# A change to a kernel

A Trainium2 kernel in raw Bass. Each change is traced through the code before it is run; then its result is given, and at the end why.

## The inputs

From the reference program:

~~~python
kernel_name = 'mk_recurrent_d1_jaxref_r8_d7aa6b'
~~~

The reference program's inputs, by name, type and shape:

~~~text
L0_attn_x: float32 [16, 512, 128]
L0_attn_conv_w: float32 [128, 1, 4]
L0_attn_conv_b: float32 [128]
L0_attn_W_r: float32 [128, 128]
L0_attn_b_r: float32 [128]
L0_attn_W_i: float32 [128, 128]
L0_attn_b_i: float32 [128]
L0_attn_log_a: float32 [128]
L0_attn_W_out: float32 [128, 128]
L0_attn_gamma: float32 [128]
L0_ffn_wqkv: float32 [2, 128, 1536]
L0_ffn_q_scale: float32 [2, 64]
L0_ffn_k_scale: float32 [2, 64]
L0_ffn_wo: float32 [2, 512, 128]
L0_ffn_ln_g: float32 [2, 128]
L0_ffn_ln_b: float32 [2, 128]
L0_ffn_w1: float32 [2, 128, 682]
L0_ffn_b1: float32 [2, 682]
L0_ffn_w2: float32 [2, 341, 128]
L0_ffn_b2: float32 [2, 128]
~~~

## The kernel

This version passes the check below. Parts that the changes do not touch are left out, as marked.

~~~python
from contextlib import ExitStack
import numpy as np
import concourse.bass as bass
from concourse import mybir
F32 = mybir.dt.float32
BF16 = mybir.dt.bfloat16
F32R = mybir.dt.float32r
ALU = mybir.AluOpType
ACT = mybir.ActivationFunctionType
AX = mybir.AxisListType.X
NB, L, D = 16, 512, 128
TPB = L // 128
NT = NB * TPB
DEPTH, HEADS, DH, WIN = 2, 8, 64, 64
INNER = HEADS * DH
HID = 341
CH = [(0, 128), (128, 128), (256, 85)]
LN_EPS = 1e-5
RMS_EPS = 1e-6
LN2 = 0.6931471805599453
class Queue:
    def __init__(self, sem):
        self.sem, self.items, self.count, self.seen, self.last = sem, [], 0, {}, None
    def wait(self, *toks):
        for t in toks:
            if t is not None and self.seen.get(id(t[0]), 0) < t[1]:
                self.seen[id(t[0])] = t[1]
                self.items.append(lambda e, t=t: e.wait_ge(t[0], t[1]))
    def put(self, ins):
        self.items.append(ins)
    def run(self, ins, *waits):
        self.wait(*waits)
        self.count += 1
        self.last = (self.sem, self.count)
        self.items.append(lambda e: ins(e).then_inc(self.sem, 1))
        return self.last
    def emit(self, e):
        for i in self.items:
            i(e)
class Dma:
    def __init__(self, sem):
        self.sem, self.count = sem, 0
    def start(self, q, out, in_, *waits):
        q.wait(*waits)
        self.count += 16
        q.put(lambda e: e.dma_start(out, in_).then_inc(self.sem, 16))
        return (self.sem, self.count)
def mm(out, lhsT, rhs, start=True, stop=True):
    return lambda e: e.matmul(out, lhsT, rhs, start=start, stop=stop, skip_group_check=True)
def tr(out, in_, ident):
    return lambda e: e.transpose(out, in_, ident)
def act(out, in_, f, **kw):
    return lambda e: e.activation(out, in_, f, **kw)
def tt(out, a, b, op):
    return lambda e: e.tensor_tensor(out, a, b, op)
def ts(out, a, s1, s2, op0, op1=None):
    if op1 is None:
        return lambda e: e.tensor_scalar(out, a, s1, None, op0)
    return lambda e: e.tensor_scalar(out, a, s1, s2, op0, op1)
def stt(out, a, s, b, op0, op1):
    return lambda e: e.scalar_tensor_tensor(out, a, s, b, op0, op1)
def cp(out, a):
    return lambda e: e.tensor_copy(out, a)
def zero(out, v=0.0):
    return lambda e: e.memset(out, v)
def program(nc, d, out):
    ctx = ExitStack()
    with ctx:
        def sb(name, shape, dt=F32):
            return ctx.enter_context(nc.sbuf_tensor(name, shape, dt))
        def sem(name):
            return ctx.enter_context(nc.semaphore(name))
        pe, sc, ve, po, sp = (Queue(sem(n)) for n in ("s_pe", "s_act", "s_dve", "s_pool", "s_sp"))
        X = sb("X", [128, NB * L])
        A = sb("A", [128, NB * L])
        B = sb("B", [128, NB * L])
        wqkv = sb("wqkv", [128, 2, 3 * INNER], F32R)
        wo = sb("wo", [128, DEPTH, 4, 128])
        w1 = sb("w1", [128, DEPTH, 2 * HID])
        w2 = sb("w2", [128, DEPTH, 3, 128])
        wr = sb("wr", [128, 3, 128])
        tabl = sb("tabl", [128, 2, TPB, 2, DH])
        cols = sb("cols", [128, 32])
        gam = sb("gam", [128, 128])
        idf = sb("idf", [128, 128])
        idb = sb("idb", [128, 128], BF16)
        avg = sb("avg", [128, 128])
# ... lines 88 to 96 left out
        nm = sb("nm", [128, 8])
        den = sb("den", [128, 8])
        rden = sb("rden", [128, 8])
        side = sb("side", [128, 3, L])
        ps = ctx.enter_context(nc.psum_tensor("ps", [128, 8, 512], F32))
        CB, BR, BI, LA, CW = (cols[:, i:i + 1] for i in range(5))
        cw = [cols[:, 4 + j:5 + j] for j in range(4)]
        def lcol(l, j):
            return cols[:, 8 + 9 * l + j:9 + 9 * l + j]
        one, eps_ln, eps_rms, ln2x8, mln2 = (cst[:, i:i + 1] for i in range(5))
        ld = Dma(sem("s_ld"))
        lw = Dma(sem("s_lw"))
        lt = Dma(sem("s_tab"))
        lq = Dma(sem("s_qks"))
        ring = [Dma(sem(f"s_x{i}")) for i in range(2)]
        xd = d["x"].rearrange("b (t p) d -> b p t d", p=128)
        od = out.rearrange("b (t p) d -> b p t d", p=128)
        def load_x(b, buf, *waits):
            return ring[b % 2].start(sp, buf.rearrange("p (t d) -> p t d", t=TPB), xd[b], *waits)
        xr = [side[:, 0, :], side[:, 1, :]]
        xnb = side[:, 2, :]
        xtok = {0: load_x(0, xr[0])}
        for t_, n in ((cols, "cols"), (idf, "idf")):
            small = ld.start(sp, t_[:], d[n])
        xtok[1] = load_x(1, xr[1])
        wraw = B[:, 0:3 * INNER]
        wq0 = lq.start(sp, wraw, d["wqkv"][:, 0, :])
        for t_, n in ((idb, "idb"), (mask, "mask"), (avg, "avg"), (wo, "wo"),
                      (w1, "w1"), (w2, "w2"), (wr, "wr")):
            big = lw.start(sp, t_[:], d[n])
        big = lw.start(sp, gam[:], d["gamma"].partition_broadcast(128))
        for i, v in enumerate((1.0, LN_EPS, RMS_EPS, 8 * LN2, -LN2)):
            ve.run(zero(cst[:, i:i + 1], v))
            consts = ve.last
        def split(hi, lo, x, ehi, elo, *waits, whi=()):
            k = ehi.run(act(hi, x, ACT.Copy) if ehi is sc else cp(hi, x), *waits, *whi)
            return k, elo.run(tt(lo, x, hi.bitcast(F32), ALU.subtract), k, *waits)
        def barrier():
            toks = [q.last for q in (pe, sc, ve, po) if q.last]
            for q in (pe, sc, ve, po, sp):
                q.wait(*toks)
        ATTN = "natural_log_exp_and_others"
        sc.put(lambda e: e.preload_act_table_set(ATTN))
        sc.wait(consts)
        ax, ez, u, dd, lnu, ru, half, nx, mx = (ab[:, i:i + 1] for i in range(9))
        hbr, hbi = ab[:, 9:10], ab[:, 10:11]
        k = ve.run(ts(nx, LA, -1.0, None, ALU.mult), small)
        k = ve.run(tt(ax, LA, nx, ALU.max), k)
        k = sc.run(act(ez, ax, ACT.Exp, scale=-1.0), k)
        k = ve.run(ts(u, ez, 1.0, None, ALU.add), k)
        k2 = sc.run(act(lnu, u, ACT.Ln), k)
        k = ve.run(ts(dd, u, -1.0, None, ALU.add), k)
        k = ve.run(tt(dd, ez, dd, ALU.subtract), k)
        ve.run(ts(mx, nx, 0.0, None, ALU.max))
        k = ve.run(lambda e: e.reciprocal(ru, u), k)
        k = ve.run(stt(dd, dd, ru, lnu, ALU.mult, ALU.add), k, k2)
        k = ve.run(tt(dd, dd, mx, ALU.add), k)
        decay = ve.run(ts(half, dd, -4.0, None, ALU.mult), k)
        ve.run(ts(hbr, BR, 0.5, None, ALU.mult))
        ve.run(ts(hbi, BI, 0.5, None, ALU.mult))
        ghalf = ve.run(ts(gam[:], gam[:], 0.5, None, ALU.mult), big)
        F = {}
        def ln_stats(b):
            xb = xr[b % 2].rearrange("p (t d) -> p t d", t=TPB)
            ve.wait(xtok[b])
            for t in range(TPB):
                k = ve.run(lambda e, t=t: e.bn_stats(st[:, t, :], xb[:, t, :]))
            ve.wait(k, F.get(("ln", b - 1)), F.get(("nrm", b - 1)))
            for t in range(TPB):
                k = ve.run(lambda e, t=t: e.bn_aggr(mv[:, t, :], st[:, t, :]))
            F["st", b] = k
        def ln_root(b):
            k = sc.run(act(rst[:], mv[:, :, 1], ACT.Ln, bias=eps_ln), F["st", b], F.get(("nrm", b - 1)))
            F["ln", b] = sc.run(act(rst[:], rst[:], ACT.Exp, scale=-0.5), k)
        def ln_apply(b):
            xb = xr[b % 2].rearrange("p (t d) -> p t d", t=TPB)
            ve.wait(F["ln", b], F.get(("tx", b - 1)))
            for t in range(TPB):
                k = ve.run(ts(xnb[:, t * 128:(t + 1) * 128], xb[:, t, :], mv[:, t, 0:1], rst[:, t:t + 1],
                              ALU.subtract, ALU.mult))
            F["nrm", b] = k
            if b + 2 < NB:
                xtok[b + 2] = load_x(b + 2, xr[b % 2], k)
        def ln_turn(b, bank, *waits):
            pe.wait(F["nrm", b], small, *waits)
            for t in range(TPB):
                k = pe.run(tr(ps[:, bank, t * 128:(t + 1) * 128], xnb[:, t * 128:(t + 1) * 128], idf[:]))
            F["tx", b] = k
            F["lnbank", b] = bank
        def ln_keep(b):
            F["x", b] = sc.run(act(X[:, b * L:(b + 1) * L], ps[:, F["lnbank", b], :], ACT.Copy), F["tx", b])
            return F["x", b]
# ... lines 189 to 196 left out
        wk = [side[:, 0, :], side[:, 1, :]]
        def rec_decay(b):
            r, w = B[:, b * L:(b + 1) * L], wk[b % 2]
            F["a", b] = sc.run(act(r, r, ACT.Exp, scale=half, bias=half), decay)
        def rec_a2(b):
            r, w = B[:, b * L:(b + 1) * L], wk[b % 2]
            F["a2", b] = po.run(tt(w, r, r, ALU.mult), F["a", b], F.get(("in", b - 2)), F.get(("sum", b - 2)))
        def rec_root(b):
            w = wk[b % 2]
            F["a2n", b] = ve.run(ts(w, w, 1.0, -1.0, ALU.min, ALU.mult), F["a2", b])
        def rec_root2(b):
            w = wk[b % 2]
            k = sc.run(act(w, w, ACT.Ln, bias=one), F["a2n", b])
            F["rt", b] = sc.run(act(w, w, ACT.Exp, scale=0.5, bias=mln2), k)
        def rec_input(b):
            a = A[:, b * L:(b + 1) * L]
            F["in", b] = po.run(tt(a, a, wk[b % 2], ALU.mult), F["rt", b])
        def rec_scan(b):
            a, r = A[:, b * L:(b + 1) * L], B[:, b * L:(b + 1) * L]
            F["hs", b] = ve.run(lambda e: e.tensor_tensor_scan(a, r, a, 0.0, ALU.mult, ALU.add), F["in", b])
        def rec_out(b, bank, *waits):
            a = A[:, b * L:(b + 1) * L]
            pe.wait(F["hs", b], *waits)
            for t in range(TPB):
                k = pe.run(mm(ps[:, bank, t * 128:(t + 1) * 128], a[:, t * 128:(t + 1) * 128], wr[:, 2, :]))
            F["mmo", b], F["obank", b] = k, bank
        def rec_keep(b):
            F["out", b] = sc.run(act(A[:, b * L:(b + 1) * L], ps[:, F["obank", b], :], ACT.Copy), F["mmo", b])
            return F["out", b]
        def rec_square(b):
            F["sqo", b] = sc.run(act(xnb, A[:, b * L:(b + 1) * L], ACT.Square), F["out", b], F.get(("sum", b - 1)))
        def rec_sum(b):
            k = ve.run(lambda e: e.tensor_reduce(ro[:], xnb.rearrange("p (t d) -> p t d", t=TPB), AX, ALU.add),
                       F["sqo", b], F.get(("s", b - 1)))
            F["sum", b] = k
        def rec_rms(b):
            k = sc.run(act(ro[:], ro[:], ACT.Ln, scale=1.0 / D, bias=eps_rms), F["sum", b])
            F["rms", b] = sc.run(act(ro[:], ro[:], ACT.Exp, scale=-0.5), k)
        def rec_scale(b):
            ve.wait(F["rms", b], ghalf)
            for t in range(TPB):
                a = A[:, b * L + t * 128:b * L + (t + 1) * 128]
                F["s", b] = ve.run(stt(a, a, ro[:, t:t + 1], gam[:], ALU.mult, ALU.mult))
        ln_stats(0)
        ln_root(0)
        ln_apply(0)
        ln_turn(0, 7)
        ln_keep(0)
        ln_stats(1)
        ln_root(1)
        def split_wqkv(x, eng, *waits):
            for c in range(3):
                n = slice(c * 512, (c + 1) * 512)
                W["wqkv", c] = split(wqkv[:, 0, n], wqkv[:, 1, n], x[:, n], sc, eng, *waits)[1]
        W = {}
        split_wqkv(wraw, ve, wq0)
        vs_lo = [Dma(sem(f"s_vl{t}")) for t in range(TPB)]
        vs_hi = [Dma(sem(f"s_vh{t}")) for t in range(TPB)]
        for l in range(DEPTH):
            actx = ExitStack()
            def sa(name, shape, dt=F32):
                return actx.enter_context(nc.sbuf_tensor(f"{name}_{l}", shape, dt))
            t1, t2, t3, sqk = (sa(n_, [128, 1024]) for n_ in ("t1", "t2", "t3", "sqk"))
            P, PT, qbd = (sa(n_, [128, 8, 128]) for n_ in ("P", "PT", "qbd"))
            kT = sa("kT", [128, 4, 64 + 256])
            Vn, Vs = (sa(n_, [128, TPB, INNER]) for n_ in ("Vn", "Vs"))
            oT = sa("oT", [128, 4, L])
            hT = sa("hT", [128, 2, 2, L], F32R)
            h2, sq, rsd = (sa(n_, [128, L]) for n_ in ("h2", "sq", "rsd"))
            ve.run(zero(qbd[:]))
            ve.run(zero(kT[:, :, 0:64]))
            ve.run(zero(Vs[0:64, 0, :]))
            ve.run(zero(h2[64:128, 0:1]))
            zeros = ve.run(zero(hT[64:128, :, :, 0:1].bitcast(F32)))
            if l:
                sc.put(lambda e: e.preload_act_table_set(ATTN))
            qv = t2[:, 0:256].rearrange("p (i s e) -> p i s e", i=2, s=2)
            tb = lt.start(sp, tabl[:], d["tab"])
            for i, n in enumerate(("q_scale", "k_scale")):
                lq.start(sp, qv[:, i, 0, :], d[n][l].partition_broadcast(128))
                lq.start(sp, qv[:, i, 1, 0:32], d[n][l, 32:64].partition_broadcast(128))
                qt = lq.start(sp, qv[:, i, 1, 32:64], d[n][l, 0:32].partition_broadcast(128))
            for i in range(2):
                for s in range(2):
                    k = ve.run(tt(tabl[:, i, :, s, :], tabl[:, i, :, s, :],
                                  qv[:, i, s, :].unsqueeze(1).to_broadcast([128, TPB, DH]), ALU.mult), qt, tb)
            tabk = k
            T = {}
            tq = [t1, t3]
            def vbank(i):
                return 2 if i % 2 else 7
            def obank(i):
                return vbank(i + 4)
            def spare(i):
                return T.get(("v", min(i, NT - 1))), T.get(("o", min(i - 4, NT - 1))), T.get(("misc", i - 2))
            HALF = (slice(0, 64), 0), (slice(64, 128), 1)
            def shift_in(b):
                x = X[:, b * L:(b + 1) * L]
                ve.wait(T.get(("vm", 4 * b - 5)), F["x", b])
                for p, o in HALF:
                    T["hi", b] = ve.run(cp(hT[p, b % 2, 0, o:], x[p, 0:L - o]))
            def shift_rest(b):
                x = X[:, b * L:(b + 1) * L]
                for p, o in HALF:
                    po.wait(T["hi", b], po.last)
                    T["h", b] = po.run(tt(hT[p, b % 2, 1, o:], x[p, 0:L - o], hT[p, b % 2, 0, o:].bitcast(F32), ALU.subtract))
                po.wait(po.last)
            def turn_qk(i):
                c0 = tq[i % 2][:]
# ... lines 306 to 311 left out
                T["tqk", i] = k
            def keep_q(i):
                src = ps[:, 5, :].rearrange("p (g q) -> p g q", q=64)
                sc.run(act(qbd[0:64, :, 0:64], src[0:64], ACT.Copy), T["tp", i, 5], T.get(("sim", i - 1)))
                T["qk", i] = sc.run(act(qbd[64:128, :, 64:128], src[64:128], ACT.Copy))
            def keep_k(i):
                t = i % TPB
                s0 = 64 + (t % 2) * 128
                ve.wait(T["tp", i, 6], T.get(("sim", i - 1)))
                if t == 2:
                    ve.run(cp(kT[:, :, 0:64], kT[:, :, 256:320]), T["kt", i - 1])
                T["kt", i] = ve.run(cp(kT[:, :, s0:s0 + 128], ps[:, 6, :].rearrange("p (c q) -> p c q", c=4)))
            def product(o, b, t, n):
                pe.wait(W["wqkv", n])
                for j, (p, q) in enumerate(((1, 0), (0, 1), (0, 0))):
                    k = pe.run(mm(o, hT[:, b % 2, p, t * 128:(t + 1) * 128], wqkv[:, q, n * 512:(n + 1) * 512], j == 0, j == 2))
                return k
            def qk_proj(i):
                b, t = divmod(i, TPB)
                pe.wait(T["h", b], T.get(("t2", i - 1)), big, zeros)
                for n in range(2):
                    k = product(ps[:, n, :], b, t, n)
                T["qkv", i] = k
            def square(i):
                s2 = sqk[:].rearrange("p (h e) -> p h e", e=DH)
                s16 = ps[:, 0:2, :].rearrange("p i (h e) -> p (i h) e", e=DH)
                T["s2", i] = sc.run(act(s2, s16, ACT.Square), T["qkv", i], T.get(("ss", i - 1)))
            def norm_sum(i):
                s2 = sqk[:].rearrange("p (h e) -> p h e", e=DH)
                k = ve.run(lambda e: e.tensor_reduce(ss[:], s2, AX, ALU.add), T["s2", i], T.get(("rr", i - 1)))
                T["ss", i] = ve.run(ts(ss[:], ss[:], 1e-24, None, ALU.max), k)
            def rotate(i, part):
# ... lines 344 to 348 left out
                if part == 0:
                    C = tabl[:, :, t, 0, :].unsqueeze(2).to_broadcast([128, 2, HEADS, DH])
# ... lines 351 to 356 left out
            def add_qk(i):
                r1 = tq[i % 2]
                T["add", i] = po.run(tt(r1[:], r1[:], t2[:], ALU.add), T["t2", i])
            def v_proj(i):
                b, t = divmod(i, TPB)
                pe.wait(T["h", b], F["x", b], T.get(("misc", i - 2)), T.get(("v", i - 1)), T.get(("o", i - 4)))
                T["vm", i] = product(ps[:, vbank(i), :], b, t, 2)
            def keep_v(i):
                t = i % TPB
                T["v", i] = sc.run(act(Vn[:, t, :], ps[:, vbank(i), :], ACT.Copy), T["vm", i], T.get(("av", i - 4)),
                                   T.get(("vs", i - 4)), T.get(("vslo", i - 3)))
                shift_v(i)
            def shift_v(i):
                t = i % TPB
                if t > 0:
                    T["vslo", i] = vs_lo[t].start(sp, Vs[0:64, t, :], Vn[64:128, t - 1, :], T["v", i], T.get(("av", i - 4)))
                T["vs", i] = vs_hi[t].start(sp, Vs[64:128, t, :], Vn[0:64, t, :], T["v", i], T.get(("av", i - 4)))
            def norm_rt(i):
                k = sc.run(act(rr[:], ss[:], ACT.Ln, scale=65536.0), T["ss", i], T.get(("tn", i - 1)))
                T["rr", i] = sc.run(act(rr[:], rr[:], ACT.Exp, scale=-0.5, bias=ln2x8), k)
            def scale_qk(i):
                v = tq[i % 2][:].rearrange("p (h e) -> p h e", e=DH)
                T["tn", i] = po.run(tt(v, v, rr[:].unsqueeze(2).to_broadcast([128, 16, DH]), ALU.mult),
                                    T["add", i], T["rr", i])
            def turn_p(i):
                pe.wait(T.get(("qk", i + 1)), T.get(("kt", i + 1)))
                for g in range(8):
                    pe.wait(T["pn", i, g // 4])
                    k = pe.run(tr(ps[:, 5 + g // 4, (g % 4) * 128:(g % 4 + 1) * 128], P[:, g, :], idf[:]))
                T["tp2", i] = k
            def keep_p(i):
                T["PT", i] = sc.run(act(PT[:], ps[:, 5:7, :].rearrange("p s (g q) -> p (s g) q", g=4), ACT.Copy),
                                    T["tp2", i], T.get(("av", i - 1)))
# ... lines 390 to 403 left out
            def row_max(i, s):
                S4 = ps[:, 3 + s, :].rearrange("p (g k) -> p g k", g=4)
                T["nm", i, s] = ve.run(lambda e: e.tensor_reduce(nm[:, 4 * s:4 * s + 4], S4, AX, ALU.max, negate=True),
                                       T["sim", i, s], T.get(("e", i - 1, s)))
# ... lines 408 to 413 left out
            def invert(i, s):
                T["rd", i, s] = ve.run(lambda e: e.reciprocal(rden[:, 4 * s:4 * s + 4], den[:, 4 * s:4 * s + 4]),
                                       T["e", i, s], T.get(("pn", i - 1, s)))
            def normalise(i, s):
                g = slice(4 * s, 4 * s + 4)
                T["pn", i, s] = po.run(tt(P[:, g, :], P[:, g, :], rden[:, g].unsqueeze(2).to_broadcast([128, 4, 128]),
                                          ALU.mult), T["rd", i, s])
            def attend(i):
                b, t = divmod(i, TPB)
                pe.wait(T["PT", i], T["v", i], T["vs", i], T.get(("vslo", i)), T.get(("o", i - 1)), T.get(("v", i + 2)), T.get(("misc", i + 2)))
                for c in range(4):
                    for w in range(2):
                        for hh in range(2):
                            V = Vn if w else Vs
# ... lines 428 to 431 left out
            def keep_o(i):
                b, t = divmod(i, TPB)
                T["o", i] = sc.run(act(oT[:, :, t * 128:(t + 1) * 128],
                                       ps[:, obank(i), :].rearrange("p (c q) -> p c q", c=4), ACT.Copy),
                                   T["av", i], T.get(("wo", b - 1)))
            def proj(b, z):
                pe.wait(T["o", 4 * b + 3], T.get(("misc", z)), *spare(z))
                for c in range(4):
                    k = pe.run(mm(ps[:, vbank(z), :], wo[:, l, c, :], oT[:, c, :], c == 0, c == 3))
                T["wo", b] = k
            def proj_add(b, z):
                x = X[:, b * L:(b + 1) * L]
                T["misc", z] = T["xa", b] = ve.run(tt(x, ps[:, vbank(z), :], x, ALU.add), T["wo", b], F["cv", b])
            def shift_h2(b):
                x = X[:, b * L:(b + 1) * L]
                ve.run(cp(h2[0:64, :], x[0:64, :]), T["xa", b], T.get(("hc", b - 1)))
                T["h2", b] = ve.run(cp(h2[64:128, 1:L], x[64:128, 0:L - 1]))
            def mean(b, z):
                T["mu", b] = pe.run(mm(ps[:, vbank(z), :], avg[:], h2[:]), T["h2", b], *spare(z))
            def centre(b, z):
                T["misc", z] = T["hc", b] = ve.run(tt(sq[:], h2[:], ps[:, vbank(z), :], ALU.subtract), T["mu", b])
            def square_hc(b):
                T["sq", b] = sc.run(act(rsd[:], sq[:], ACT.Square), T["hc", b], T.get(("hn", b - 1)))
            def var(b, z):
                T["va", b] = pe.run(mm(ps[:, vbank(z), :], avg[:], rsd[:]), T["sq", b], *spare(z))
            def root_var(b, z):
                k = sc.run(act(rsd[:], ps[:, vbank(z), :], ACT.Ln, bias=eps_ln), T["va", b])
                T["misc", z] = k
                T["rs", b] = sc.run(act(rsd[:], rsd[:], ACT.Exp, scale=-0.5), k)
            def scale_hc(b):
                hn = B[:, b * L:(b + 1) * L]
                k = ve.run(tt(hn, sq[:], rsd[:], ALU.mult), T["rs", b], F.get(("hs", b)))
                T["hn", b] = ve.run(ts(hn, hn, lcol(l, 0), lcol(l, 1), ALU.mult, ALU.add), k)
            def keep_misc(b, z):
                T["misc", z] = (ln_keep if l == 0 else rec_keep)(b)
            if l:
                rec_decay(0)
                rec_a2(0)
                rec_root(0)
            shift_in(0)
            shift_rest(0)
            qk_proj(0)
            square(0)
            for i in range(NT + 8):
                m, j, n = i - 1, i - 2, i - 3
                def at(f, first, *args):
                    b, r = divmod(i - first, 4)
                    if r == 0 and 0 <= b < NB:
                        f(b, *args)
                def early(f, first, *args):
                    b, r = divmod(i - first, 4)
                    if r == 0 and 2 <= b < NB:
                        f(b, *args)
# ... lines 485 to 490 left out
                at(centre, 9, i - 1)
                if l == 0:
                    early(keep_misc, -4, i - 1)
                    if i == 2:
                        keep_misc(1, i - 1)
                else:
                    at(keep_misc, 4, i - 1)
                if 0 <= n < NT:
# ... lines 499 to 535 left out
                    add_qk(i)
                    norm_rt(i)
                    scale_qk(i)
                if l == 0 and i == 3:
                    shift_rest(1)
                if i % 4 == 2 and i // 4 + 1 < NB and (l, i) != (0, 2):
                    shift_rest(i // 4 + 1)
                if l:
                    at(rec_a2, -2)
# ... lines 545 to 549 left out
                at(var, 10, i)
                if l == 0:
                    early(ln_turn, -5, vbank(i), *spare(i))
                    if i == 1:
                        ln_turn(1, vbank(i), *spare(i))
                else:
                    at(rec_out, 3, vbank(i), *spare(i))
                at(shift_h2, 7)
                at(scale_hc, 11)
                if l == 0:
                    if i == 0:
                        ln_apply(1)
                    early(ln_stats, -8)
                    early(ln_apply, -7)
                    at(conv, 0, 0)
# ... lines 565 to 567 left out
                    at(rec_scan, 1)
                    at(rec_sum, 7)
                    at(rec_scale, 8)
                if l == 0 and i == 2:
                    shift_in(1)
                if i % 4 == 1 and i // 4 + 1 < NB and (l, i) != (0, 1):
                    shift_in(i // 4 + 1)
            barrier()
            actx.close()
            fctx = ExitStack()
            def sf(name, shape, dt=F32):
                return fctx.enter_context(nc.sbuf_tensor(f"{name}_{l}", shape, dt))
            gl, hxf = (sf(n_, [128, 3, L]) for n_ in ("gl", "hxf"))
            hx = sf("hx", [128, 2, 3, 2, L], F32R)
            hnr = sf("hnr", [128, 2, 2, L], F32R)
            w1r = sf("w1r", [128, 2, 2 * HID], F32R)
            w2r = sf("w2r", [128, 2, 3, 128], F32R)
            xg = sf("xg", [128, 4, L])
            ti = [xg[:, i, :] for i in range(2)]
            U = {}
            U["w1"] = split(w1r[:, 0, :], w1r[:, 1, :], w1[:, l, :], sc, ve, big)[1]
            U["w2"] = split(w2r[:, 0], w2r[:, 1], w2[:, l], sc, ve, big)[1]
            THREE = ((1, 0), (0, 1), (0, 0))
            def split_hn(b):
                U["hi", b], U["lo", b] = split(hnr[:, b % 2, 0, :], hnr[:, b % 2, 1, :], B[:, b * L:(b + 1) * L], sc, po,
                                               U.get(("hn", b - 2)))
            def up(b):
                pe.wait(U["w1"], U["lo", b])
                def three(bank, o, n):
                    for c, (p, q) in enumerate(THREE):
                        k = pe.run(mm(ps[0:n, bank, :], w1r[:, q, o:o + n], hnr[:, b % 2, p, :], c == 0, c == 2))
                    return k
                for j, (o, n) in enumerate(CH):
                    pe.wait(U.get(("g", j)))
                    kg = three(3 + j, HID + o, n)
                    pe.wait(U.get(("a", j)))
                    ka = three(j, o, n)
                    U["g", j] = sc.run(act(gl[0:n, j, :], ps[0:n, 3 + j, :], ACT.Gelu, bias=lcol(l, 6 + j)[0:n, :]),
                                       kg, U.get(("a", j)))
                    U["a", j] = ve.run(stt(hxf[0:n, j, :], ps[0:n, j, :], lcol(l, 3 + j)[0:n, :],
                                           gl[0:n, j, :], ALU.add, ALU.mult), ka, U["g", j], U.get(("xl", j)))
                U["hn", b] = ka
            def split_hx(b):
                for j, (o, n) in enumerate(CH):
                    U["xl", j] = split(hx[0:n, b % 2, j, 0, :], hx[0:n, b % 2, j, 1, :], hxf[0:n, j, :], sc, po,
                                       U["a", j], U.get(("y", b - 2)))[1]
                U["h", b] = U["xl", 2]
            def down(b):
                pe.wait(U["h", b], U["w2"], U.get(("x", b - 1)))
                for j, (o, n) in enumerate(CH):
                    for c, (p, q) in enumerate(THREE):
                        k = pe.run(mm(ps[:, 6, :], w2r[0:n, q, j, :], hx[0:n, b % 2, j, p, :], j + c == 0, j + c == 4))
                U["y", b] = k
                x = X[:, b * L:(b + 1) * L]
                F["x", b] = U["x", b] = ve.run(stt(x, ps[:, 6, :], lcol(l, 2), x, ALU.add, ALU.add), k)
            def gates(b):
                xc, r = A[:, b * L:(b + 1) * L], B[:, b * L:(b + 1) * L]
                k = pe.run(mm(ps[:, 7, :], wr[:, 0, :], xc), F["cv", b], U.get(("ti", b - 1)), big)
                F["r", b] = k = sc.run(act(r, ps[:, 7, :], ACT.Tanh, scale=0.5, bias=hbr), k, U["lo", b])
                U["gr"] = k
            def gates2(b):
                xc = A[:, b * L:(b + 1) * L]
                k = pe.run(mm(ps[:, 7, :], wr[:, 1, :], xc), U["gr"])
                U["ti", b] = k = sc.run(act(ti[b % 2], ps[:, 7, :], ACT.Tanh, scale=0.5, bias=hbi), k, U.get(("xi", b - 2)))
                U["xi", b] = ve.run(stt(xc, ti[b % 2], 1.0, xc, ALU.add, ALU.mult), k)
            xe = [xg[:, i, :] for i in range(2)]
            ge = [xg[:, 2 + i, :] for i in range(2)]
            def end_turn(b):
                x = X[:, b * L:(b + 1) * L]
                pe.wait(U["x", b], U.get(("sy", b - 1)))
                for t in range(TPB):
                    k = pe.run(tr(ps[:, 7, t * 128:(t + 1) * 128], x[:, t * 128:(t + 1) * 128], idf[:]))
                U["th", b] = sc.run(act(ge[b % 2], ps[:, 7, :], ACT.Tanh, scale=0.5), k, U.get(("st", b - 2)))
            def end_out(b):
                g = ge[b % 2]
                k = ve.run(stt(g, g, 1.0, ps[:, 7, :], ALU.add, ALU.mult), U["th", b])
                U["sy", b] = k
                k = ve.run(tt(g, g, A[:, b * L:(b + 1) * L], ALU.mult), k, F["s", b])
                k = ve.run(tt(g, g, xe[b % 2], ALU.add), k, xtok[b])
                U["st", b] = st_out[b % 2].start(sp, od[b], g.rearrange("p (t d) -> p t d", t=TPB), k)
                if b + 2 < NB:
                    xtok[b + 2] = load_x(b + 2, xe[b % 2], k)
            if l:
                st_out = [Dma(sem(f"s_o{i}")) for i in range(2)]
                for b in range(2):
                    xtok[b] = load_x(b, xe[b])
            else:
                wraw = sf("wraw", [128, 3 * INNER])
                split_wqkv(wraw, ve, lw.start(sp, wraw[:], d["wqkv"][:, 1, :]))
            split_hn(0)
            for b in range(NB + 3):
                if b + 1 < NB:
                    split_hn(b + 1)
                if b < NB:
                    up(b)
                    split_hx(b)
                if 0 <= b - 1 < NB:
                    if l == 0:
                        gates(b - 1)
# ... lines 667 to 674 left out
        last = {i: U["st", NB - 2 + i] for i in range(2)}
        sp.wait(*last.values())
        block = ctx.enter_context(nc.Block())
        @block.tensor
        def _(e):
            pe.emit(e)
        @block.scalar
        def _(e):
            sc.emit(e)
        @block.vector
        def _(e):
            ve.emit(e)
        @block.gpsimd
        def _(e):
            po.emit(e)
        @block.sync
        def _(e):
            sp.emit(e)
def constants():
    f = np.float32
    half = np.arange(0, DH, 2, dtype=f)
# ... lines 696 to 701 left out
    scale = np.power(base[None, :].astype(np.float64), power[:, None].astype(np.float64))
    scale = np.concatenate([scale, scale], -1)
    cos, sin = np.cos(fr), np.sin(fr)
    sgn = np.concatenate([-np.ones(32), np.ones(32)])[None, :]
    tab = np.stack([np.stack([8 * cos * scale, 8 * sin * scale * sgn], 1),
                    np.stack([cos / scale, sin / scale * sgn], 1)], 0)
    tab = tab.reshape(2, TPB, 128, 2, DH).transpose(2, 0, 1, 3, 4).astype(f)
# ... lines 709 to 720 left out
def kernel(**inputs):
# ... lines 722 to 725 left out
    tab, mask, eye = constants()
# ... lines 727 to 747 left out
    d = {n: nc.dram_tensor(f"in_{n}", v.shape, mybir.dt.from_np(v.dtype), kind="ExternalInput").ap() for n, v in feed.items()}
    out = nc.dram_tensor("out_0", (NB, L, D), F32, kind="ExternalOutput").ap()
# ... lines 750 to 753 left out
~~~

## The check

Each version is built for the chip and then run in the instruction-level simulator with its race detector on. The run must end, and the outputs must be finite and agree with the reference within bounds. A version can fail by a data race, a semaphore race, a deadlock, NaN or inf, wrong values, a read of memory that it has not written, or a refusal by the build. The simulator fills memory that was never written with NaN and refuses most reads of bytes that still belong to an earlier tile. The race detector takes semaphore waits and drains, with what follows from them, as order. Queue order serves between TensorE's matmuls and transposes, except in the row-tile case below; on another engine it does not order a compute instruction's write after an earlier compute instruction's read, whatever the distance. It also counts as data races, when nothing orders them, two engines on one PSUM bank and 32-partition quadrant, reads included; two matmuls from different row tiles of one tiling mode into one bank and quadrant; and two Pool instructions in which different Q7 cores both read or both write the same 16 partitions, the cores being counted from each operand's start partition. A wait on an engine's compute instruction covers its earlier compute instructions. Most reads of SBUF or PSUM bytes last written under another tensor's name are refused, padding included.

## Change 1, to the kernel above

~~~diff
--- before.py
+++ after.py
@@ -97,6 +97,8 @@
         nm = sb("nm", [128, 8])
         den = sb("den", [128, 8])
         rden = sb("rden", [128, 8])
+        oT = sb("oT", [128, 4, L])
+        h2, sq, rsd = (sb(n_, [128, L]) for n_ in ("h2", "sq", "rsd"))
         side = sb("side", [128, 3, L])
         ps = ctx.enter_context(nc.psum_tensor("ps", [128, 8, 512], F32))
         CB, BR, BI, LA, CW = (cols[:, i:i + 1] for i in range(5))
@@ -127,7 +129,7 @@
         big = lw.start(sp, gam[:], d["gamma"].partition_broadcast(128))
         for i, v in enumerate((1.0, LN_EPS, RMS_EPS, 8 * LN2, -LN2)):
             ve.run(zero(cst[:, i:i + 1], v))
-            consts = ve.last
+        consts = ve.run(zero(h2[64:128, 0:1]))
         def split(hi, lo, x, ehi, elo, *waits, whi=()):
             k = ehi.run(act(hi, x, ACT.Copy) if ehi is sc else cp(hi, x), *waits, *whi)
             return k, elo.run(tt(lo, x, hi.bitcast(F32), ALU.subtract), k, *waits)
@@ -138,24 +140,24 @@
         ATTN = "natural_log_exp_and_others"
         sc.put(lambda e: e.preload_act_table_set(ATTN))
         sc.wait(consts)
+        F = {}
         ax, ez, u, dd, lnu, ru, half, nx, mx = (ab[:, i:i + 1] for i in range(9))
         hbr, hbi = ab[:, 9:10], ab[:, 10:11]
-        k = ve.run(ts(nx, LA, -1.0, None, ALU.mult), small)
-        k = ve.run(tt(ax, LA, nx, ALU.max), k)
-        k = sc.run(act(ez, ax, ACT.Exp, scale=-1.0), k)
-        k = ve.run(ts(u, ez, 1.0, None, ALU.add), k)
-        k2 = sc.run(act(lnu, u, ACT.Ln), k)
-        k = ve.run(ts(dd, u, -1.0, None, ALU.add), k)
-        k = ve.run(tt(dd, ez, dd, ALU.subtract), k)
-        ve.run(ts(mx, nx, 0.0, None, ALU.max))
-        k = ve.run(lambda e: e.reciprocal(ru, u), k)
-        k = ve.run(stt(dd, dd, ru, lnu, ALU.mult, ALU.add), k, k2)
-        k = ve.run(tt(dd, dd, mx, ALU.add), k)
-        decay = ve.run(ts(half, dd, -4.0, None, ALU.mult), k)
-        ve.run(ts(hbr, BR, 0.5, None, ALU.mult))
-        ve.run(ts(hbi, BI, 0.5, None, ALU.mult))
-        ghalf = ve.run(ts(gam[:], gam[:], 0.5, None, ALU.mult), big)
-        F = {}
+        def set_decay():
+            k = ve.run(ts(nx, LA, -1.0, None, ALU.mult), small)
+            k = ve.run(tt(ax, LA, nx, ALU.max), k)
+            k = sc.run(act(ez, ax, ACT.Exp, scale=-1.0), k)
+            k = ve.run(ts(u, ez, 1.0, None, ALU.add), k)
+            k2 = sc.run(act(lnu, u, ACT.Ln), k)
+            k = ve.run(ts(dd, u, -1.0, None, ALU.add), k)
+            k = ve.run(tt(dd, ez, dd, ALU.subtract), k)
+            ve.run(ts(mx, nx, 0.0, None, ALU.max))
+            k = ve.run(lambda e: e.reciprocal(ru, u), k)
+            k = ve.run(stt(dd, dd, ru, lnu, ALU.mult, ALU.add), k, k2)
+            k = ve.run(tt(dd, dd, mx, ALU.add), k)
+            F["decay"] = ve.run(ts(half, dd, -4.0, None, ALU.mult), k)
+            ve.run(ts(hbr, BR, 0.5, None, ALU.mult))
+            ve.run(ts(hbi, BI, 0.5, None, ALU.mult))
         def ln_stats(b):
             xb = xr[b % 2].rearrange("p (t d) -> p t d", t=TPB)
             ve.wait(xtok[b])
@@ -197,7 +199,7 @@
         wk = [side[:, 0, :], side[:, 1, :]]
         def rec_decay(b):
             r, w = B[:, b * L:(b + 1) * L], wk[b % 2]
-            F["a", b] = sc.run(act(r, r, ACT.Exp, scale=half, bias=half), decay)
+            F["a", b] = sc.run(act(r, r, ACT.Exp, scale=half, bias=half), F["decay"])
         def rec_a2(b):
             r, w = B[:, b * L:(b + 1) * L], wk[b % 2]
             F["a2", b] = po.run(tt(w, r, r, ALU.mult), F["a", b], F.get(("in", b - 2)), F.get(("sum", b - 2)))
@@ -233,7 +235,7 @@
             k = sc.run(act(ro[:], ro[:], ACT.Ln, scale=1.0 / D, bias=eps_rms), F["sum", b])
             F["rms", b] = sc.run(act(ro[:], ro[:], ACT.Exp, scale=-0.5), k)
         def rec_scale(b):
-            ve.wait(F["rms", b], ghalf)
+            ve.wait(F["rms", b], F["ghalf"])
             for t in range(TPB):
                 a = A[:, b * L + t * 128:b * L + (t + 1) * 128]
                 F["s", b] = ve.run(stt(a, a, ro[:, t:t + 1], gam[:], ALU.mult, ALU.mult))
@@ -242,14 +244,24 @@
         ln_apply(0)
         ln_turn(0, 7)
         ln_keep(0)
-        ln_stats(1)
-        ln_root(1)
-        def split_wqkv(x, eng, *waits):
-            for c in range(3):
-                n = slice(c * 512, (c + 1) * 512)
-                W["wqkv", c] = split(wqkv[:, 0, n], wqkv[:, 1, n], x[:, n], sc, eng, *waits)[1]
+        def split_wqkv(c, x, *waits):
+            n = slice(c * 512, (c + 1) * 512)
+            W["wqkv", c] = split(wqkv[:, 0, n], wqkv[:, 1, n], x, sc, ve, *waits)[1]
+        def set_tables(l, buf):
+            qv = buf.rearrange("p (i s e) -> p i s e", i=2, s=2)
+            tb = lt.start(sp, tabl[:], d["tab"])
+            for i, n in enumerate(("q_scale", "k_scale")):
+                lq.start(sp, qv[:, i, 0, :], d[n][l].partition_broadcast(128))
+                lq.start(sp, qv[:, i, 1, 0:32], d[n][l, 32:64].partition_broadcast(128))
+                qt = lq.start(sp, qv[:, i, 1, 32:64], d[n][l, 0:32].partition_broadcast(128))
+            for i in range(2):
+                for s in range(2):
+                    k = ve.run(tt(tabl[:, i, :, s, :], tabl[:, i, :, s, :],
+                                  qv[:, i, s, :].unsqueeze(1).to_broadcast([128, TPB, DH]), ALU.mult), qt, tb)
+            return k
         W = {}
-        split_wqkv(wraw, ve, wq0)
+        for c in range(3):
+            split_wqkv(c, wraw[:, c * 512:(c + 1) * 512], wq0)
         vs_lo = [Dma(sem(f"s_vl{t}")) for t in range(TPB)]
         vs_hi = [Dma(sem(f"s_vh{t}")) for t in range(TPB)]
         for l in range(DEPTH):
@@ -260,34 +272,23 @@
             P, PT, qbd = (sa(n_, [128, 8, 128]) for n_ in ("P", "PT", "qbd"))
             kT = sa("kT", [128, 4, 64 + 256])
             Vn, Vs = (sa(n_, [128, TPB, INNER]) for n_ in ("Vn", "Vs"))
-            oT = sa("oT", [128, 4, L])
             hT = sa("hT", [128, 2, 2, L], F32R)
-            h2, sq, rsd = (sa(n_, [128, L]) for n_ in ("h2", "sq", "rsd"))
-            ve.run(zero(qbd[:]))
-            ve.run(zero(kT[:, :, 0:64]))
-            ve.run(zero(Vs[0:64, 0, :]))
-            ve.run(zero(h2[64:128, 0:1]))
-            zeros = ve.run(zero(hT[64:128, :, :, 0:1].bitcast(F32)))
+            hzero = ve.run(zero(hT[64:128, :, :, 0:1].bitcast(F32)))
             if l:
                 sc.put(lambda e: e.preload_act_table_set(ATTN))
-            qv = t2[:, 0:256].rearrange("p (i s e) -> p i s e", i=2, s=2)
-            tb = lt.start(sp, tabl[:], d["tab"])
-            for i, n in enumerate(("q_scale", "k_scale")):
-                lq.start(sp, qv[:, i, 0, :], d[n][l].partition_broadcast(128))
-                lq.start(sp, qv[:, i, 1, 0:32], d[n][l, 32:64].partition_broadcast(128))
-                qt = lq.start(sp, qv[:, i, 1, 32:64], d[n][l, 0:32].partition_broadcast(128))
-            for i in range(2):
-                for s in range(2):
-                    k = ve.run(tt(tabl[:, i, :, s, :], tabl[:, i, :, s, :],
-                                  qv[:, i, s, :].unsqueeze(1).to_broadcast([128, TPB, DH]), ALU.mult), qt, tb)
-            tabk = k
-            T = {}
+            if l == 0:
+                tabk = set_tables(0, t2[:, 0:256])
+            T, U = {}, {}
             tq = [t1, t3]
             def vbank(i):
                 return 2 if i % 2 else 7
             def obank(i):
                 return vbank(i + 4)
+            def bank(i):
+                return vbank(i) if i < NT + 3 else 7
             def spare(i):
+                if i >= NT + 3:
+                    return (U.get("side"),)
                 return T.get(("v", min(i, NT - 1))), T.get(("o", min(i - 4, NT - 1))), T.get(("misc", i - 2))
             HALF = (slice(0, 64), 0), (slice(64, 128), 1)
             def shift_in(b):
@@ -312,7 +313,7 @@
                 T["tqk", i] = k
             def keep_q(i):
                 src = ps[:, 5, :].rearrange("p (g q) -> p g q", q=64)
-                sc.run(act(qbd[0:64, :, 0:64], src[0:64], ACT.Copy), T["tp", i, 5], T.get(("sim", i - 1)))
+                sc.run(act(qbd[0:64, :, 0:64], src[0:64], ACT.Copy), T["tp", i, 5], zeros, T.get(("sim", i - 1)))
                 T["qk", i] = sc.run(act(qbd[64:128, :, 64:128], src[64:128], ACT.Copy))
             def keep_k(i):
                 t = i % TPB
@@ -328,7 +329,7 @@
                 return k
             def qk_proj(i):
                 b, t = divmod(i, TPB)
-                pe.wait(T["h", b], T.get(("t2", i - 1)), big, zeros)
+                pe.wait(T["h", b], T.get(("t2", i - 1)), big, hzero)
                 for n in range(2):
                     k = product(ps[:, n, :], b, t, n)
                 T["qkv", i] = k
@@ -435,28 +436,28 @@
                                        ps[:, obank(i), :].rearrange("p (c q) -> p c q", c=4), ACT.Copy),
                                    T["av", i], T.get(("wo", b - 1)))
             def proj(b, z):
-                pe.wait(T["o", 4 * b + 3], T.get(("misc", z)), *spare(z))
+                pe.wait(T["o", 4 * b + 3], T.get(("misc", z)) if z < NT + 3 else None, *spare(z))
                 for c in range(4):
-                    k = pe.run(mm(ps[:, vbank(z), :], wo[:, l, c, :], oT[:, c, :], c == 0, c == 3))
+                    k = pe.run(mm(ps[:, bank(z), :], wo[:, l, c, :], oT[:, c, :], c == 0, c == 3))
                 T["wo", b] = k
             def proj_add(b, z):
                 x = X[:, b * L:(b + 1) * L]
-                T["misc", z] = T["xa", b] = ve.run(tt(x, ps[:, vbank(z), :], x, ALU.add), T["wo", b], F["cv", b])
+                T["misc", z] = U["side"] = T["xa", b] = ve.run(tt(x, ps[:, bank(z), :], x, ALU.add), T["wo", b], F["cv", b])
             def shift_h2(b):
                 x = X[:, b * L:(b + 1) * L]
                 ve.run(cp(h2[0:64, :], x[0:64, :]), T["xa", b], T.get(("hc", b - 1)))
                 T["h2", b] = ve.run(cp(h2[64:128, 1:L], x[64:128, 0:L - 1]))
             def mean(b, z):
-                T["mu", b] = pe.run(mm(ps[:, vbank(z), :], avg[:], h2[:]), T["h2", b], *spare(z))
+                T["mu", b] = pe.run(mm(ps[:, bank(z), :], avg[:], h2[:]), T["h2", b], *spare(z))
             def centre(b, z):
-                T["misc", z] = T["hc", b] = ve.run(tt(sq[:], h2[:], ps[:, vbank(z), :], ALU.subtract), T["mu", b])
+                T["misc", z] = U["side"] = T["hc", b] = ve.run(tt(sq[:], h2[:], ps[:, bank(z), :], ALU.subtract), T["mu", b])
             def square_hc(b):
                 T["sq", b] = sc.run(act(rsd[:], sq[:], ACT.Square), T["hc", b], T.get(("hn", b - 1)))
             def var(b, z):
-                T["va", b] = pe.run(mm(ps[:, vbank(z), :], avg[:], rsd[:]), T["sq", b], *spare(z))
+                T["va", b] = pe.run(mm(ps[:, bank(z), :], avg[:], rsd[:]), T["sq", b], *spare(z))
             def root_var(b, z):
-                k = sc.run(act(rsd[:], ps[:, vbank(z), :], ACT.Ln, bias=eps_ln), T["va", b])
-                T["misc", z] = k
+                k = sc.run(act(rsd[:], ps[:, bank(z), :], ACT.Ln, bias=eps_ln), T["va", b])
+                T["misc", z] = U["side"] = k
                 T["rs", b] = sc.run(act(rsd[:], rsd[:], ACT.Exp, scale=-0.5), k)
             def scale_hc(b):
                 hn = B[:, b * L:(b + 1) * L]
@@ -464,15 +465,27 @@
                 T["hn", b] = ve.run(ts(hn, hn, lcol(l, 0), lcol(l, 1), ALU.mult, ALU.add), k)
             def keep_misc(b, z):
                 T["misc", z] = (ln_keep if l == 0 else rec_keep)(b)
+            shift_in(0)
+            for p, o in HALF:
+                T["h", 0] = ve.run(tt(hT[p, 0, 1, o:], X[p, 0:L - o], hT[p, 0, 0, o:].bitcast(F32), ALU.subtract), T["hi", 0])
+            if l == 0:
+                ln_stats(1)
+                ln_root(1)
+                ln_apply(1)
+                ln_turn(1, 7, F["x", 0])
+                ln_keep(1)
+            ve.run(zero(kT[:, :, 0:64]))
+            ve.run(zero(Vs[0:64, 0, :]))
+            zeros = ve.run(zero(qbd[:]))
+            qk_proj(0)
+            square(0)
             if l:
                 rec_decay(0)
                 rec_a2(0)
                 rec_root(0)
-            shift_in(0)
-            shift_rest(0)
-            qk_proj(0)
-            square(0)
-            for i in range(NT + 8):
+            else:
+                set_decay()
+            for i in range(NT + 3):
                 m, j, n = i - 1, i - 2, i - 3
                 def at(f, first, *args):
                     b, r = divmod(i - first, 4)
@@ -491,8 +504,6 @@
                 at(centre, 9, i - 1)
                 if l == 0:
                     early(keep_misc, -4, i - 1)
-                    if i == 2:
-                        keep_misc(1, i - 1)
                 else:
                     at(keep_misc, 4, i - 1)
                 if 0 <= n < NT:
@@ -536,9 +547,7 @@
                     add_qk(i)
                     norm_rt(i)
                     scale_qk(i)
-                if l == 0 and i == 3:
-                    shift_rest(1)
-                if i % 4 == 2 and i // 4 + 1 < NB and (l, i) != (0, 2):
+                if i % 4 == 2 and i // 4 + 1 < NB:
                     shift_rest(i // 4 + 1)
                 if l:
                     at(rec_a2, -2)
@@ -550,15 +559,11 @@
                 at(var, 10, i)
                 if l == 0:
                     early(ln_turn, -5, vbank(i), *spare(i))
-                    if i == 1:
-                        ln_turn(1, vbank(i), *spare(i))
                 else:
                     at(rec_out, 3, vbank(i), *spare(i))
                 at(shift_h2, 7)
                 at(scale_hc, 11)
                 if l == 0:
-                    if i == 0:
-                        ln_apply(1)
                     early(ln_stats, -8)
                     early(ln_apply, -7)
                     at(conv, 0, 0)
@@ -568,29 +573,34 @@
                     at(rec_scan, 1)
                     at(rec_sum, 7)
                     at(rec_scale, 8)
-                if l == 0 and i == 2:
-                    shift_in(1)
-                if i % 4 == 1 and i // 4 + 1 < NB and (l, i) != (0, 1):
+                if i % 4 == 1 and i // 4 + 1 < NB:
                     shift_in(i // 4 + 1)
             barrier()
+            root_var(NB - 2, NT + 2)
+            scale_hc(NB - 2)
+            tail = NT + 3
             actx.close()
             fctx = ExitStack()
             def sf(name, shape, dt=F32):
                 return fctx.enter_context(nc.sbuf_tensor(f"{name}_{l}", shape, dt))
-            gl, hxf = (sf(n_, [128, 3, L]) for n_ in ("gl", "hxf"))
+            gl, hxf = (sf(n_, [128, 2, L]) for n_ in ("gl", "hxf"))
             hx = sf("hx", [128, 2, 3, 2, L], F32R)
             hnr = sf("hnr", [128, 2, 2, L], F32R)
             w1r = sf("w1r", [128, 2, 2 * HID], F32R)
             w2r = sf("w2r", [128, 2, 3, 128], F32R)
             xg = sf("xg", [128, 4, L])
             ti = [xg[:, i, :] for i in range(2)]
-            U = {}
             U["w1"] = split(w1r[:, 0, :], w1r[:, 1, :], w1[:, l, :], sc, ve, big)[1]
             U["w2"] = split(w2r[:, 0], w2r[:, 1], w2[:, l], sc, ve, big)[1]
             THREE = ((1, 0), (0, 1), (0, 0))
             def split_hn(b):
                 U["hi", b], U["lo", b] = split(hnr[:, b % 2, 0, :], hnr[:, b % 2, 1, :], B[:, b * L:(b + 1) * L], sc, po,
-                                               U.get(("hn", b - 2)))
+                                               T["hn", b], U.get(("hn", b - 2)))
+            def split_hx(b, j):
+                n = CH[j][1]
+                U["xl", j % 2] = split(hx[0:n, b % 2, j, 0, :], hx[0:n, b % 2, j, 1, :], hxf[0:n, j % 2, :], sc, po,
+                                       U["a", j], U.get(("y", b - 2)))[1]
+                U["h", b] = U["xl", j % 2]
             def up(b):
                 pe.wait(U["w1"], U["lo", b])
                 def three(bank, o, n):
@@ -602,16 +612,12 @@
                     kg = three(3 + j, HID + o, n)
                     pe.wait(U.get(("a", j)))
                     ka = three(j, o, n)
-                    U["g", j] = sc.run(act(gl[0:n, j, :], ps[0:n, 3 + j, :], ACT.Gelu, bias=lcol(l, 6 + j)[0:n, :]),
-                                       kg, U.get(("a", j)))
-                    U["a", j] = ve.run(stt(hxf[0:n, j, :], ps[0:n, j, :], lcol(l, 3 + j)[0:n, :],
-                                           gl[0:n, j, :], ALU.add, ALU.mult), ka, U["g", j], U.get(("xl", j)))
+                    U["g", j] = sc.run(act(gl[0:n, j % 2, :], ps[0:n, 3 + j, :], ACT.Gelu, bias=lcol(l, 6 + j)[0:n, :]),
+                                       kg, U.get(("stt", j % 2)))
+                    U["stt", j % 2] = U["a", j] = ve.run(stt(hxf[0:n, j % 2, :], ps[0:n, j, :], lcol(l, 3 + j)[0:n, :],
+                                           gl[0:n, j % 2, :], ALU.add, ALU.mult), ka, U["g", j], U.get(("xl", j % 2)))
+                    split_hx(b, j)
                 U["hn", b] = ka
-            def split_hx(b):
-                for j, (o, n) in enumerate(CH):
-                    U["xl", j] = split(hx[0:n, b % 2, j, 0, :], hx[0:n, b % 2, j, 1, :], hxf[0:n, j, :], sc, po,
-                                       U["a", j], U.get(("y", b - 2)))[1]
-                U["h", b] = U["xl", 2]
             def down(b):
                 pe.wait(U["h", b], U["w2"], U.get(("x", b - 1)))
                 for j, (o, n) in enumerate(CH):
@@ -622,26 +628,26 @@
                 F["x", b] = U["x", b] = ve.run(stt(x, ps[:, 6, :], lcol(l, 2), x, ALU.add, ALU.add), k)
             def gates(b):
                 xc, r = A[:, b * L:(b + 1) * L], B[:, b * L:(b + 1) * L]
-                k = pe.run(mm(ps[:, 7, :], wr[:, 0, :], xc), F["cv", b], U.get(("ti", b - 1)), big)
+                k = pe.run(mm(ps[:, 7, :], wr[:, 0, :], xc), F["cv", b], U.get("side"), big)
                 F["r", b] = k = sc.run(act(r, ps[:, 7, :], ACT.Tanh, scale=0.5, bias=hbr), k, U["lo", b])
-                U["gr"] = k
+                U["side"] = k
             def gates2(b):
                 xc = A[:, b * L:(b + 1) * L]
-                k = pe.run(mm(ps[:, 7, :], wr[:, 1, :], xc), U["gr"])
-                U["ti", b] = k = sc.run(act(ti[b % 2], ps[:, 7, :], ACT.Tanh, scale=0.5, bias=hbi), k, U.get(("xi", b - 2)))
+                k = pe.run(mm(ps[:, 7, :], wr[:, 1, :], xc), U["side"])
+                U["side"] = k = sc.run(act(ti[b % 2], ps[:, 7, :], ACT.Tanh, scale=0.5, bias=hbi), k, U.get(("xi", b - 2)))
                 U["xi", b] = ve.run(stt(xc, ti[b % 2], 1.0, xc, ALU.add, ALU.mult), k)
             xe = [xg[:, i, :] for i in range(2)]
             ge = [xg[:, 2 + i, :] for i in range(2)]
             def end_turn(b):
                 x = X[:, b * L:(b + 1) * L]
-                pe.wait(U["x", b], U.get(("sy", b - 1)))
+                pe.wait(U["x", b], U.get("side"))
                 for t in range(TPB):
                     k = pe.run(tr(ps[:, 7, t * 128:(t + 1) * 128], x[:, t * 128:(t + 1) * 128], idf[:]))
                 U["th", b] = sc.run(act(ge[b % 2], ps[:, 7, :], ACT.Tanh, scale=0.5), k, U.get(("st", b - 2)))
             def end_out(b):
                 g = ge[b % 2]
                 k = ve.run(stt(g, g, 1.0, ps[:, 7, :], ALU.add, ALU.mult), U["th", b])
-                U["sy", b] = k
+                U["side"] = k
                 k = ve.run(tt(g, g, A[:, b * L:(b + 1) * L], ALU.mult), k, F["s", b])
                 k = ve.run(tt(g, g, xe[b % 2], ALU.add), k, xtok[b])
                 U["st", b] = st_out[b % 2].start(sp, od[b], g.rearrange("p (t d) -> p t d", t=TPB), k)
@@ -652,15 +658,36 @@
                 for b in range(2):
                     xtok[b] = load_x(b, xe[b])
             else:
-                wraw = sf("wraw", [128, 3 * INNER])
-                split_wqkv(wraw, ve, lw.start(sp, wraw[:], d["wqkv"][:, 1, :]))
+                qs = sf("qs", [128, 256])
+                F["ghalf"] = ve.run(ts(gam[:], gam[:], 0.5, None, ALU.mult), big)
             split_hn(0)
             for b in range(NB + 3):
                 if b + 1 < NB:
                     split_hn(b + 1)
                 if b < NB:
                     up(b)
-                    split_hx(b)
+                if l == 0 and 3 <= b < 6:
+                    x = xg[:, 2, :]
+                    split_wqkv(b - 3, x, ring[0].start(sp, x, d["wqkv"][:, 1, (b - 3) * 512:(b - 2) * 512], W.get(("wqkv", b - 4)) if b > 3 else None))
+                if l == 0 and b == 6:
+                    tabk = set_tables(1, qs[:])
+                if b == 0:
+                    proj(NB - 1, tail)
+                    proj_add(NB - 1, tail)
+                    shift_h2(NB - 1)
+                    if l:
+                        rec_sum(NB - 1)
+                if b == 1:
+                    mean(NB - 1, tail + 1)
+                    centre(NB - 1, tail + 1)
+                    square_hc(NB - 1)
+                if b == 2:
+                    var(NB - 1, tail + 2)
+                    root_var(NB - 1, tail + 2)
+                    scale_hc(NB - 1)
+                    if l:
+                        rec_rms(NB - 1)
+                        rec_scale(NB - 1)
                 if 0 <= b - 1 < NB:
                     if l == 0:
                         gates(b - 1)
~~~

### Trace

1. The hunks in order:
   - `oT`, `h2`, `sq`, `rsd` become permanent SBUF tensors. The zero of `h2[64:128, 0:1]` is issued once and becomes `consts`.
   - The decay constants become `set_decay()`; `ghalf` becomes `F["ghalf"]`.
   - `split_wqkv` takes one column block; `set_tables(l, buf)` is a function. `ln_stats(1)`/`ln_root(1)` leave the prologue.
   - The layer start keeps only `hzero`; the `qbd`, `kT`, `Vs` zeros move later. `bank` and a new branch of `spare` are added.
   - `keep_q` waits `zeros`; `qk_proj` waits `hzero`. proj/mean/var and their readers use `bank(z)` and set `U["side"]`.
   - Before the loop: `shift_in(0)`, the low half on `ve`, and for l = 0 the whole LN of sequence 1 through PSUM bank 7. The loop runs to NT+3, and its special cases for sequence 1 go.
   - After the barrier: `root_var(14, 66)`, `scale_hc(14)`. The feed-forward gets two-slot `gl`/`hxf`, `split_hx` inside `up`, and `U["side"]` for bank 7.
   - wqkv

2. Space. Bytes per partition moved to permanent: 8192 + 6144 = 14336. The attention phase keeps its total of 72704: t1..sqk 16384, P/PT/qbd 12288, kT 5120, Vn/Vs 16384, hT 8192, plus the moved 14336. The feed-forward phase is now gl+hxf 8192, hx 24576, hnr 8192, w1r 5456, w2r 3072, xg 8192, qs 1024, which is 58704; with 14336 it is 73040. The peak rises by 336 bytes. Printed permanents come to X/A/B 98304, wqkv 12288, wo 4096, w1 5456, w2 3072, wr 1536, tabl 4096, cols 128, gam/idf/avg 1536, idb 256, side 6144, nm/den/rden 96: 137008. With 73040 that is 210048 against about 212992. Lines 88 to 96 are left out, so the total cannot be finished. They must fit in about 3100 bytes in the passing code and in about 2800 now, and of the visible names `st`, `mv`, `rst`, `ab`, `cst`, `ss` are small. No refusal follows.

3. `h2` column 0 of the upper half: is it still zero in layer 1? `shift_h2` writes `h2[64:128, 1:L]` only, so the single memset survives, under one name.

4. Loop end. The last i is 66. For b = 14, `at(var, 10, i)` falls on 66 with z = 66, bank 7, and `scale_hc` at 11 would be 67. The explicit `root_var(NB - 2, NT + 2)` and `scale_hc(NB - 2)` supply those. For b = 15, `shift_h2` at 7 would be 67, so it is supplied at b == 0. The loop call of `proj` is in left-out lines; its wait on `("misc", z)` fits z = 4b+6 issued at i = 4b+7, which is 67 for b = 15. That is consistent with the explicit call.

5. Bank 7 in the tail. `proj(15, 67)` waits `U["side"]`, the Ln of `root_var(14)`. `proj_add` sets side; `mean` waits it; `centre` sets it; `gates(0)` waits it. At b == 2 `var` waits side, and `root_var` sets it before `gates(1)`. In layer 1 `end_turn` leaves side unset until `end_out`, so a tail matmul between them would destroy data. Those calls are in lines 667 to 674, left out. `range(NB + 3)` leaves room for the `end_turn` and `end_out` calls after the tail; no fault is shown.

6. Two-slot `gl`/`hxf`. For b = 0 the slots are 0, 1, 0. At j = 2 the Gelu waits `("stt", 0)`, the reader at j = 0; the new stt waits `("xl", 0)`, which waited for the high copy. At b = 1, j = 0, the same keys hold the j = 2 tokens. `U["h", b]` is the last Pool token and covers the earlier ones. `hx[b % 2]` is guarded by `("y", b - 2)`. PE waits only on the previous b's `g` and `a`, so no cycle forms.

7. Weight reload. At b = 4 the DMA into `xg[:, 2, :]` waits `W["wqkv", 0]`, whose low half waited for the high half. `ring[0]` has one load in flight. In layer 0 `ti` uses only `xg` slots 0 and 1. `tabl` is overwritten at b = 6; its layer-0 readers finished before `barrier()`, which also holds `sp`.

8. Moved waits. `ve` no longer waits `big` early. `gam` is scaled under `big` in the feed-forward before `rec_scale` waits `F["ghalf"]`; `qk_proj` still waits `big`. `keep_q` gets `zeros`, the last of three Vector memsets. The low half of `hT` on `ve` waits `T["hi", 0]`. The ScalarE readers of `hbr` come after a barrier.

9. Sequence 1 before the loop. The lines are `ln_turn(1, 7, F["x", 0])` and `ln_keep(1)`. PE transposes into bank 7 after the ScalarE copy of sequence 0 left it. `ln_keep(1)` then reads `ps[:, 7, :]` on ScalarE, giving `F["x", 1]`. Who writes bank 7 next? `vbank(0)` is 7, so it is `v_proj(0)`.

10. `v_proj(0)` waits `T["h", b], F["x", b]` with b = 0, then `("misc", -2)`, `("v", -1)`, `("o", -4)`, all absent. `product` adds `W["wqkv", 2]`. Is `F["x", 1]` implied? `T["h", 0]` is a Vector instruction issued before `ln_stats(1)`. `F["x", 0]` is the earlier ScalarE copy. `W["wqkv", c]` are prologue Vector tokens. `qk_proj(0)` just before waits `T["h", 0]`, `big`, `hzero` and W. None of these follows `ln_keep(1)`. Neither does PE's own `tx` token: it precedes the copy.

11. Could another PE wait come between? Waits that would cover it are those behind `square(0)`, such as `T["t2", 0]` if rotate follows `norm_sum(0)`. That token is waited by `qk_proj(1)`, whose place is in left-out lines. At i = 0 the stages m, j, n are negative, so transposes, sims and attend emit nothing. `v_proj(0)` and `keep_v(0)` belong to iteration 0, since `spare(0)` reads `("v", 0)`. `qk_proj(1)` must wait until `rotate(0)` empties banks 0 and 1, so its natural place is after `v_proj(0)`. Before the change, sequence 1 went through `vbank(1)` = 2 with `keep_misc(1, 1)` setting `("misc", 1)`; that protection is gone here and no replacement is printed.

12. The Trainium skill states that PE writing while ScalarE reads one bank and quadrant is a collision, to be guarded with semaphores by bank. The values at risk are X of sequence 1. Even if the six matmuls of `qk_proj(0)` usually give the copy time, time is not order to the detector.

13. Weighing. The tail, slots and reloads close on their tokens. The open place is the `v_proj(0)` write to bank 7 against `ln_keep(1)`'s read, met almost at the start. Only an unseen placement of `qk_proj(1)` before `v_proj(0)` would order it. The forecast is a data race on PSUM bank 7.

Verdict before the run: it fails with a data race (chance of passing: 27 in 100).

### Result

The version failed with a semaphore race.

~~~text
SemaphoreRace: Activation (I-9591) waits for semaphore $108 s_qks >= 16, which can be met by SP (I-19612) (incremented it to 16) and also by SP (I-19625) (incremented it to 48): on hardware the wait may pass after either.
~~~

## Trying a fix

ScalarE's I-9591 waits for `s_qks` >= 16, the wait of the first `split_wqkv` copy on `wq0`. SP's I-19612 is that load. The q and k scale loads in `set_tables` use the same `lq`: the first raises it to 32, the second, I-19625, to 48. Before the change the early `ghalf` made VectorE wait for `big`, issued after `wq0`. SP reached the scale loads only after `F["nrm", 0]`, hence after `wq0` landed. Moving `ghalf` removed that order. A repair must keep scale increments away from this wait. A semaphore of its own for `wq0` covers both ScalarE and VectorE waits without delaying a load. The second edit mends another lost order: `v_proj(0)` waits for `("misc", -2)`, which nothing sets after `ln_keep(1)`.

~~~diff
--- before.py
+++ after.py
@@ -123,5 +123,5 @@
         xtok[1] = load_x(1, xr[1])
         wraw = B[:, 0:3 * INNER]
-        wq0 = lq.start(sp, wraw, d["wqkv"][:, 0, :])
+        wq0 = Dma(sem("s_wq")).start(sp, wraw, d["wqkv"][:, 0, :])
         for t_, n in ((idb, "idb"), (mask, "mask"), (avg, "avg"), (wo, "wo"),
                       (w1, "w1"), (w2, "w2"), (wr, "wr")):
@@ -474,5 +474,5 @@
                 ln_apply(1)
                 ln_turn(1, 7, F["x", 0])
-                ln_keep(1)
+                keep_misc(1, -2)
             ve.run(zero(kT[:, :, 0:64]))
             ve.run(zero(Vs[0:64, 0, :]))
~~~

`s_wq` receives one increment of 16, so no other load can meet its waits. `lq` now serves only scale loads: layer 0 waits for all six, and layer 1 issues its six behind the barrier. `keep_misc(1, -2)` gives `v_proj(0)` the token of the ScalarE copy, issued earlier, so no cycle forms. One semaphore is added and no SBUF. The left-out lines of the shortened loop and of the feed-forward tail remain the main risk. Chance of passing: 80 in 100.

The patched version passed the check.

The run confirms that `s_wq` and the token from `keep_misc(1, -2)` together pass; the patched version was not run on a chip. `s_wq` cures the semaphore race and gives up no overlap between loads. The bank-7 edit was not tested alone, and its need rests on the left-out place of `qk_proj(1)`. In the first try's cause, "hence after `wq0` landed" rests on VectorE's wait for `big`; issue order alone does not prove landing.

## Why change 1 failed

A wait for at least a count tolerates an uncounted increment if it is ordered after the wait, or after the increments that the wait counted; here the scale loads' increments were neither. The passing kernel shared `lq` too. Its early wait on `big` likely gave the second kind of order.

A chip is exposed as well. The Trainium skill says that with two DMAs in flight on one semaphore, engine completions of the later one can fill the count before the earlier has landed. The split could then read stale `wraw` (not run).

The trace in hindsight. No step visited `lq`. Step 1 named `set_tables` and step 7 checked only `ring[0]`. Step 8 is where it went wrong: "`ve` no longer waits `big` early" was seen, but from it only `gam` and the wait on `big` in `qk_proj` were followed. Listing the `lq.start` calls (one for `wq0`, six in `set_tables`) beside the ScalarE and VectorE waits at 16, and then SP's waits between them, would have shown seven loads on one counter, with nothing ordering the later six after either those waits or the first load's increments.

The bank-7 suspicion of steps 9 to 11 was not what the run reported. The patched version sets `T["misc", -2]` through `keep_misc(1, -2)`, which `v_proj(0)` waits through `T.get(("misc", i - 2))`. Whether the detector would have raised that fault without the edit is not shown. The space sums of step 2 recount correctly.

To carry over. When a change removes or moves a wait that, directly or through other queues, held back a later DMA's issue, list every load sharing a semaphore with an earlier one. Check that the later increments still come after each partial-count wait, or after the increments it counts, or give that load its own semaphore.
